# A change to a kernel

A Trainium2 kernel in raw Bass. Each change is traced through the code before it is run; then its result is given, and at the end why.

## The inputs

From the reference program:

~~~python
kernel_name = 'mk_vit_tower_cls_d4_tok_img256_r4_d806f5'
~~~

The reference program's inputs, by name, type and shape:

~~~text
x: float32 [8, 1, 1024, 64]
cls_tok: float32 [1, 1, 64]
L0_tok_d_gamma_batched: float32 [1024, 1024]
L0_tok_Wq: float32 [64, 64]
L0_tok_bq: float32 [64]
L0_tok_Wk: float32 [64, 64]
L0_tok_bk: float32 [64]
L0_tok_Wv: float32 [64, 64]
L0_tok_bv: float32 [64]
L0_tok_Wo: float32 [64, 64]
L0_tok_bo: float32 [64]
L0_tok_prelu_a: float32 []
L0_attn_Wq: float32 [64, 256]
L0_attn_Wkv: float32 [64, 512]
L0_attn_Wout: float32 [256, 64]
L0_attn_bout: float32 [64]
L0_attn_Wg: float32 [64, 256]
L0_attn_bg: float32 [256]
L0_attn_lq1: float32 [16]
L0_attn_lk1: float32 [16]
L0_attn_lq2: float32 [16]
L0_attn_lk2: float32 [16]
L0_attn_ln_gamma: float32 [32]
L0_attn_ln_beta: float32 [32]
L0_ffn_attention_mask: float32 [8, 1, 1, 1024]
L0_ffn_wr: float32 [64, 1]
L0_ffn_br: float32 [1]
L0_ffn_w1: float32 [64, 256]
L0_ffn_b1: float32 [256]
L0_ffn_w2: float32 [256, 64]
L0_ffn_b2: float32 [64]
L1_attn_Wq_comp: float32 [64, 64]
L1_attn_Wkv_comp: float32 [64, 64]
L1_attn_Wqc: float32 [64, 48]
L1_attn_Wqr: float32 [64, 16]
L1_attn_Wkc: float32 [64, 48]
L1_attn_Wkr: float32 [64, 16]
L1_attn_Wv: float32 [64, 64]
L1_ffn_weight: float32 [1, 8, 64, 64]
L1_ffn_proj_w: float32 [8, 64]
L1_ffn_proj_b: float32 [8]
L1_ffn_scale: float32 [1, 1, 64]
L2_attn_qkv_w: float32 [64, 192]
L2_attn_qkv_b: float32 [192]
L2_attn_proj_w: float32 [64, 64]
L2_attn_proj_b: float32 [64]
L2_attn_rpb_table: float32 [127, 8]
L2_ffn_Wg: float32 [64, 8]
L2_ffn_bg: float32 [8]
L2_ffn_W1: float32 [8, 64, 256]
L2_ffn_b1: float32 [8, 256]
L2_ffn_W2: float32 [8, 256, 64]
L2_ffn_b2: float32 [8, 64]
L3_attn_Wq: float32 [64, 64]
L3_attn_Wk: float32 [64, 64]
L3_attn_Wv: float32 [64, 64]
L3_ffn_ln1_w: float32 [64]
L3_ffn_ln2_w: float32 [64]
L3_ffn_wq: float32 [64, 64]
L3_ffn_wk: float32 [32, 64]
L3_ffn_wv: float32 [32, 64]
L3_ffn_wo: float32 [64, 64]
L3_ffn_router_w: float32 [8, 64]
L3_ffn_w1: float32 [8, 170, 64]
L3_ffn_w2: float32 [8, 64, 170]
L3_ffn_w3: float32 [8, 170, 64]
~~~

## The kernel

This version passes the check below. Parts that the changes do not touch are left out, as marked.

~~~python
import math
from contextlib import ExitStack, contextmanager
import concourse.bass as bass
from concourse import mybir
B, T0, D = 8, 1024, 64
T = T0 + 1
PT, NT = 114, 9
TP = PT * NT
NC, CW = 3, 342
TPB = 8
LAMBDA_INIT = 0.8 - 0.6 * math.exp(-0.3)
CAPACITY = T // 2 - 1
NEG = -1e30
RPB = 127
RPB0 = T - 1 - (RPB - 1)
SPLITS_Q = (0, 0, 0, 1, 1, 2)
SPLITS_K = (0, 1, 2, 0, 1, 0)
LAST = 9
def build(nc, A, scratch, out, stop_after=LAST):
# ... lines 20 to 27 stand in the diff
    def step(*names):
        used = pool_sems[0:len(names)]
        with nc.Block() as block:
            yield (block, *used)
        nc.all_engine_barrier(sems_to_clear=range(used[0].num, used[-1].num + 1))
    def chain(eng, sem):
        count = [0]
        def link(ins):
            count[0] += 1
            ins.then_inc(sem, 1)
            eng.wait_ge(sem, count[0])
        return link
    with stack:
        PS = stack.enter_context(nc.psum_tensor("PS", [128, 8, 512], fp32))
        ident = sb("ident", [128, 128])
        ident_bf = sb("ident_bf", [128, 128], bf16)
        flip = sb("flip", [PT, PT])
# ... lines 45 to 57 left out
        bias_q = sb("bias_q", [PT, 2, 8, RPB])
        bias_k = sb("bias_k", [PT, 2, 8, 128])
        wsign = sb("wsign", [24, 64 * 64], bf16)
        W = {}
# ... lines 62 to 72 left out
        lam = sb("lam", [PT, 8])
# ... lines 74 to 83 left out
        sq = sb("sq", [PT, NT, D])
        stat = sb("stat", [PT, 4, 72])
        xT = sb("xT", [65, TP])
# ... lines 87 to 114 stand in the diff
            return ap.unsqueeze(2).to_broadcast([ap.shape[0], ap.shape[1], n])
        loads = [(W["tWq"][0:64, :], A["L0_tok_Wq"]), (W["tWq"][64:65, :], A["L0_tok_bq"]),
                 (W["tWk"][0:64, :], A["L0_tok_Wk"]), (W["tWk"][64:65, :], A["L0_tok_bk"]),
# ... lines 118 to 143 left out
        for part in range(3):
# ... lines 145 to 147 left out
            def _(sp):
                for dst, src in loads:
                    sp.dma_start(dst, src).then_inc(weights_loaded, 16)
                sp.wait_ge(weights_loaded, 16 * len(loads))
# ... lines 152 to 178 left out
        with step("made", "raised", "loaded", "stored") as (block, made, raised, loaded, stored):
# ... lines 180 to 191 left out
            def _(dve):
# ... lines 193 to 198 left out
                dve.wait_ge(loaded, 32)
                link(nc.vector.tensor_scalar(table[:, 1:1 + RPB], raw[:, 0:RPB], raw[:, RPB - 1:RPB], None, ALU.subtract))
                link(nc.vector.tensor_scalar(flipped[:, 227:227 + RPB], raw[:, RPB:2 * RPB], raw[:, RPB - 1:RPB], None, ALU.subtract))
                link(nc.vector.tensor_scalar_mul(ln_g[:, :], ln_g[:, :], 1.0 - LAMBDA_INIT))
                link(nc.vector.tensor_scalar_mul(ln_b[:, :], ln_b[:, :], 1.0 - LAMBDA_INIT))
                link(nc.vector.memset(wr_b[:, :], 1.0))
                link(nc.vector.tensor_tensor(fold[:, :], ident[:, 0:D], ident[:, D:2 * D], ALU.add))
# ... lines 206 to 212 stand in the diff
                nc.scalar.activation(lam[:, 2:4], lam[:, 0:2], ACT.Exp).then_inc(raised, 1)
        with step("loaded", "split") as (block, loaded, split):
            whole = FB[0:24, :, :].rearrange("p a n -> p (a n)")
            @block.sync
            def _(sp):
                for half in range(2):
                    for part in range(3):
                        sp.dma_start(P[8 * part:8 * part + 8, half, 0:1024], A["L1_ffn_weightT"][:, 2048 * half:2048 * half + 1024]).then_inc(loaded, 16)
                        sp.dma_start(FA[8 * part:8 * part + 8, half, 0:1024], A["L1_ffn_weightT"][:, 2048 * half + 1024:2048 * half + 2048]).then_inc(loaded, 16)
                for tile in range(2):
                    for head in range(8):
                        q0 = 227 - PT * tile
                        sp.dma_start(bias_q[:, tile, head, :], diagonal(scr_t, 1, head, q0, RPB)).then_inc(loaded, 16)
                        k0 = 1 + T - 1 - PT * (7 + tile)
# ... lines 227 to 229 left out
            def _(dve):
                dve.wait_ge(loaded, 16 * (12 + 32))
                link = chain(dve, split)
                for q, buf in enumerate((P[0:24, 0, 0:1024], FA[0:24, 0, 0:1024], P[0:24, 1, 0:1024], FA[0:24, 1, 0:1024])):
                    dst = wsign[:, 1024 * q:1024 * q + 1024]
# ... lines 235 to 298 left out
        def feature_products(groups, terms, consume, on="vector"):
            with step("product", "consumed") as (block, product, consumed):
                through_banks(block, product, consumed, feature_banks(groups, terms, consume), on)
        def token_products(width, terms, consume, on="vector"):
            with step("product", "consumed") as (block, product, consumed):
                through_banks(block, product, consumed, token_banks(width, terms, consume), on)
        def tile(ap, t):
            return ap[:, PT * t:PT * t + PT]
        def chunk(ap, c):
            return ap[:, CW * c:CW * c + CW]
# ... lines 309 to 325 left out
                def _(pool):
                    pool.wait_ge(variance, 1)
                    nc.gpsimd.tensor_tensor(stat[:, 0, 0:NT], stat[:, 3, 0:NT], minus_half[:, :], ALU.pow).then_inc(rstd, 1)
        def to_features(src, rows, dst, pad=True, scale=None):
# ... lines 330 to 355 left out
        def store_stacked(x, rows, groups, scr, splits, scale=1.0, beside=()):
            flat = x[0:rows, 0:groups, :].rearrange("p g n -> p (g n)")
            P1, P2, P3 = (parts[0:rows, s, 0:groups * TP] for s in range(3))
            with step("linked", "stored", "product", "consumed") as (block, linked, stored, product, consumed):
# ... lines 360 to 371 left out
                def _(sp):
                    count = 0
                    for slot, part in sorted(enumerate(splits), key=lambda sp_: sp_[1]):
                        sp.wait_ge(linked, (0, 1, 3, 4)[part + 1] + (scale != 1.0))
                        for g in range(groups):
                            sp.dma_start(scr.rearrange("h r s n -> (h r) s n")[rows * g:rows * g + rows, slot, :],
# ... lines 378 to 590 stand in the diff
            with step("masked") as (block, masked):
                @block.vector
                def _(dve):
                    nc.vector.tensor_scalar_mul(ap, ap, real_row[:, :]).then_inc(masked, 1)
# ... lines 595 to 597 left out
                def _(pool):
                    nc.gpsimd.memset(ap, 1.0).then_inc(done, 1)
        def experts(count, hidden, func, w1_of, b1_of, w3_of, w2_of, b2_all):
            F = hidden // 2
            K = 65 if b1_of else 64
            n_loads = 3 + bool(b1_of) + bool(w3_of)
            gate_rows = gates[:, :, :].rearrange("p t n -> p (t n)")
            first = (w1, gate_rows[0:65, 0:512].rearrange("p (a n) -> p a n", a=2))
# ... lines 606 to 609 left out
            def load(sp, e, turn, sem):
# ... lines 611 to 621 left out
                def _(pe):
                    nc.tensor.transpose(PS[0:count * NT, 0, 0:PT], wd[:, 0:count, :].rearrange("p e t -> p (e t)"), ident[0:PT, 0:PT]).then_inc(transposed, 1)
                @block.vector
                def _(dve):
                    dve.wait_ge(transposed, 1)
                    nc.vector.tensor_copy(wd_rows[0:count * NT, :], PS[0:count * NT, 0, 0:PT]).then_inc(copied, 1)
# ... lines 628 to 697 left out
                def _(act):
                    for c in (0, 2):
                        nc.scalar.activation(chunk(FA[:, 0], c), PS[:, 5 + c, 0:CW], ACT.Copy).then_inc(copied, 1)
                @block.vector
                def _(dve):
                    nc.vector.tensor_copy(chunk(FA[:, 0], 1), PS[:, 6, 0:CW]).then_inc(copied, 1)
# ... lines 704 to 736 left out
                def _(act):
                    act.wait_ge(shift_ready, 1)
                    nc.scalar.activation(raised_, shifted, ACT.Exp).then_inc(raised, 1)
# ... lines 740 to 746 left out
                def _(sp):
                    sp.dma_start(x_tok[:, :, :], A["x"].rearrange("b o (t p) d -> b (o p) t d", p=128)[b]).then_inc(loaded, 16)
                    sp.dma_start(hT[:, 0:1], A["cls_tok"]).then_inc(loaded, 16)
# ... lines 750 to 756 left out
                def _(act):
                    act.wait_ge(transposed, 1)
                    nc.scalar.activation(xT[0:64, 0:T0].rearrange("p (a n) -> p a n", a=2), PS[0:64, 0:2, :], ACT.Copy).then_inc(copied, 1)
                @block.gpsimd
                def _(pool):
                    nc.gpsimd.memset(hT[:, T:TP], 0.0).then_inc(padded, 1)
                    pool.wait_ge(padded, 1)
                    nc.gpsimd.memset(q65[64:65, :], 1.0).then_inc(padded, 1)
# ... lines 765 to 774 left out
                def _(act):
                    for n, dst in enumerate((q, k)):
                        act.wait_ge(product, 2 * n + 2)
                        nc.scalar.activation(dst.rearrange("p (a n) -> p a n", a=2), PS[0:64, 2 * n:2 * n + 2, :], ACT.Copy).then_inc(copied, 1)
                @block.vector
                def _(dve):
                    dve.wait_ge(product, 5)
                    nc.vector.tensor_copy(vt[:, :, :], PS[:, 4, :].rearrange("p (t d) -> p t d", d=D)).then_inc(copied, 1)
# ... lines 783 to 808 left out
                def _(act):
                    act.wait_ge(summed, 8)
                    for c in range(2):
                        nc.scalar.activation(ret[0:64, 512 * c:512 * c + 512], PS[64 * c:64 * c + 64, 6 + c, :], ACT.Copy).then_inc(copied, 1)
            with step("product", "linked") as (block, product, linked):
                @block.tensor
                def _(pe):
                    for c in range(2):
                        last = nc.tensor.matmul(PS[0:64, c, :], W["tWo"][:, :], ret[:, 512 * c:512 * c + 512], start=True, stop=True)
                    last.then_inc(product, 1)
# ... lines 819 to 828 left out
                def _(pe):
                    for t in range(NT):
                        last = nc.tensor.transpose(PS[0:PT, t // TPB, D * (t % TPB):D * (t % TPB) + D], tile(hT, t), ident[0:64, 0:64])
                    last.then_inc(transposed, 1)
# ... lines 833 to 840 left out
        def differential_attention():
# ... lines 842 to 849 left out
            to_values = token_banks(256, lambda t: [(tile(x64, t), W["aWv"][:, :])], lambda t0, t1, tiles: nc.scalar.activation(
                v[:, t0:t1, :, 0:32], tiles.rearrange("p t (h n) -> p t h n", n=32), ACT.Copy))
            to_gates = token_banks(256, lambda t: [(tile(xT, t), W["aWg"][:, :])],
                                   lambda t0, t1, tiles: nc.scalar.activation(gates[:, t0:t1, :], tiles, ACT.Sigmoid))
# ... lines 854 to 868 stand in the diff
                @block.vector
                def _(dve):
                    link = chain(dve, linked)
                    link(nc.vector.reduce_sum(stat[:, 0, :], a3, AX.X))
# ... lines 873 to 876 left out
                    nc.vector.tensor_scalar(stat[:, 3, :], stat[:, 2, :], 1.0 / 32, 1e-5, ALU.mult, ALU.add).then_inc(variance, 1)
# ... lines 878 to 884 left out
                def _(act):
                    act.wait_ge(variance, 1)
                    nc.scalar.activation(stat[:, 2, :], stat[:, 3, :], ACT.Sqrt).then_inc(deviation, 1)
# ... lines 888 to 894 left out
                def _(pe):
                    for c in range(NC):
                        last = nc.tensor.matmul(PS[0:PT, c, 0:CW], wr_b[:, :], chunk(xT, c), start=True, stop=True)
                    last.then_inc(product, 1)
                @block.scalar
                def _(act):
                    act.wait_ge(product, 1)
                    nc.scalar.activation(wb.rearrange("p (c n) -> p c n", n=CW), PS[0:PT, 0:3, 0:CW], ACT.Copy).then_inc(copied, 1)
# ... lines 903 to 921 left out
        def rotate(dst, main, swapped, rows, table, x, scale=1.0):
# ... lines 923 to 952 left out
                def _(dve):
                    dve.wait_ge(transposed, 1)
                    nc.vector.tensor_copy(q65[64:65, :].rearrange("p (c n) -> p c n", n=CW), PS[0:1, 0:3, 0:CW]).then_inc(copied, 1)
# ... lines 956 to 1022 left out
        def binary_experts():
# ... lines 1024 to 1030 left out
                def _(act):
                    for half in range(2):
                        nc.scalar.activation(signs[64 * half:64 * half + 64, :], xT[0:64, :], ACT.Sign).then_inc(signed, 1)
            pairs = D // 2
            with step("mixed", "signed", "multiplied", "summed", "scaled") as (block, mixed, signed, multiplied, summed, scaled):
# ... lines 1036 to 1063 left out
                def _(dve):
                    for n, (o, c) in enumerate(units):
                        dve.wait_ge(signed, n + 1)
                        if n >= SLOTS:
                            dve.wait_ge(summed, n - SLOTS + 1)
                        nc.vector.tensor_tensor(prb[:, CW * (n % SLOTS):CW * (n % SLOTS) + CW], sgb[:, CW * (n % SLOTS):CW * (n % SLOTS) + CW],
                                                chunk(signs, c), ALU.mult).then_inc(multiplied, 1)
                    dve.wait_ge(summed, len(units))
                    nc.vector.tensor_scalar_mul(q65[0:64, :].rearrange("p (c n) -> p c n", n=CW), PS[0:64, 0:3, 0:CW], bscale[:, :]).then_inc(scaled, 1)
            token_products(64, lambda t: [(tile(q65[0:64], t), ident[0:64, 0:64])], add_to_h)
        def relative_attention():
            normed()
# ... lines 1076 to 1091 stand in the diff
            normed()
            route_top2(W["rWg"][:, :], 65, False)
            experts(8, 256, ACT.Gelu, lambda e: A["L2_ffn_W1"][e], lambda e: A["L2_ffn_b1"][e], None,
                    lambda e: A["L2_ffn_W2"].rearrange("e (g p) n -> e p g n", g=2)[e], A["L2_ffn_b2"])
        def column_attention():
# ... lines 1097 to 1103 left out
            with step("scores", "maxed", "raised", "divided", "summed", "linked") as (block, scores, maxed, raised, divided, summed, linked):
                def banks(j):
                    return NC if j == 0 else j // 3 + 1
                def O(t):
                    return PS[0:PT, 6 + t // TPB, D * (t % TPB):D * (t % TPB) + D]
                @block.tensor
                def _(pe):
                    def weigh(j):
# ... lines 1112 to 1150 left out
                def _(act):
                    for j in range(NT):
                        b0, nb = 3 * (j % 2), banks(j)
                        act.wait_ge(maxed, j + 1)
                        if j >= 2:
                            act.wait_ge(summed, j - 1)
                        nc.scalar.activation(P[0:PT, j % 2, 0:CW * nb].rearrange("p (c n) -> p c n", n=CW), PS[0:PT, b0:b0 + nb, 0:CW], ACT.Exp,
                                             bias=negmax[:, 1, j:j + 1], scale=0.125, accum_out=stat[:, 0, j:j + 1]).then_inc(raised, 1)
        def grouped_block():
            normalise(h[:, :, :], xn[:, :, :], True, 1e-5)
            normalise(xn[:, :, :], tmp[:, :, 0:64], False, 1e-6)
            to_features([tmp[:, :, 0:64]], 64, [xT[0:64, :]], scale=rms1[:, :])
            x64 = xT[0:64]
# ... lines 1164 to 1179 stand in the diff
            with step("added") as (block, added):
                @block.vector
                def _(dve):
                    nc.vector.tensor_tensor(h[:, :, :], h[:, :, :], xn[:, :, :], ALU.add).then_inc(added, 1)
# ... lines 1184 to 1202 left out
    base = scr[which, head]
# ... lines 1204 to 1232 left out
    half = lambda n: np.arange(n) ^ 8
# ... lines 1234 to 1251 left out
def kernel(**inputs):
# ... lines 1253 to 1258 left out
    for name, a in _layout(inputs).items():
        arrays["in_" + name] = a
        A[name] = nc.dram_tensor("in_" + name, a.shape, _mybir.dt.from_np(a.dtype), kind="ExternalInput").ap()
# ... lines 1262 to 1271 left out
~~~

## The check

Each version is built for the chip and then run in the instruction-level simulator with its race detector on. The run must end, and the outputs must be finite and agree with the reference within bounds. A version can fail by a data race, a semaphore race, a deadlock, NaN or inf, wrong values, a read of memory that it has not written, or a refusal by the build. The simulator fills memory that was never written with NaN and refuses most reads of bytes that still belong to an earlier tile. The race detector takes semaphore waits and drains, with what follows from them, as order. Queue order serves between TensorE's matmuls and transposes, except in the row-tile case below; on another engine it does not order a compute instruction's write after an earlier compute instruction's read, whatever the distance. It also counts as data races, when nothing orders them, two engines on one PSUM bank and 32-partition quadrant, reads included; two matmuls from different row tiles of one tiling mode into one bank and quadrant; and two Pool instructions in which different Q7 cores both read or both write the same 16 partitions, the cores being counted from each operand's start partition. A wait on an engine's compute instruction covers its earlier compute instructions. Most reads of SBUF or PSUM bytes last written under another tensor's name are refused, padding included.

## Change 1, to the kernel above

~~~diff
--- before.py
+++ after.py
@@ -20,8 +20,8 @@
     fp32, bf16 = mybir.dt.float32, mybir.dt.bfloat16
     ALU, ACT, AX = mybir.AluOpType, mybir.ActivationFunctionType, mybir.AxisListType
     stack = ExitStack()
-    pool_sems = [stack.enter_context(nc.semaphore(f"step_{n}")) for n in range(15)]
-    assert pool_sems[-1].num - pool_sems[0].num == 14
+    pool_sems = [stack.enter_context(nc.semaphore(f"step_{n}")) for n in range(19)]
+    assert pool_sems[-1].num - pool_sems[0].num == 18
     def sb(name, shape, dt=fp32):
         return stack.enter_context(nc.sbuf_tensor(name, shape, dt))
     @contextmanager
@@ -87,28 +87,32 @@
         FA = sb("FA", [128, 2, TP])
         FB = sb("FB", [128, 2, TP])
         parts = sb("parts", [128, 3, 2 * TP], bf16)
-        qk = [(sb("q_pair0", [128, 2, TP], bf16), sb("k_pair0", [128, 2, TP], bf16)),
+        pair_buffers = [(sb("q_pair0", [128, 2, TP], bf16), sb("k_pair0", [128, 2, TP], bf16)),
               tuple(parts[:, s, :].rearrange("p (u n) -> p u n", u=2) for s in (0, 1)),
               tuple(FB[:, s, :].bitcast(bf16).rearrange("p (u n) -> p u n", u=2) for s in (0, 1))]
         vv = sb("vv", [PT, NT, 8 * 33])
         P = sb("P", [128, 4, TP])
         att = sb("att", [PT, NT, 256])
         att_rows = att[:, :, :].rearrange("p t n -> p (t n)")
+        att_pairs = att_rows.bitcast(bf16)
+        pair_buffers.append(tuple(att_pairs[:, 2 * TP * s:2 * TP * s + 2 * TP].rearrange("p (u n) -> p u n", u=2) for s in (0, 1)))
         q65, k65 = att_rows[0:65, 0:TP], att_rows[0:65, TP:2 * TP]
         gates = sb("gates", [PT, NT, 256])
         tmp = sb("tmp", [PT, NT, 256])
-        negmax = sb("negmax", [PT, 2, NT])
-        partmax = sb("partmax", [PT, 2 * NT, NC])
-        mparts = sb("mparts", [2 * NT, 3, PT], bf16)
+        negmax = sb("negmax", [PT, 2, 12])
+        partmax = sb("partmax", [PT, 2 * 4 * 3 * NC])
+        mparts = sb("mparts", [12, 6, PT], bf16)
         wd = sb("wd", [PT, 8, NT])
-        vpair = sb("vpair", [PT, 2, NT, 33])
-        stat_rows = sb("stat_rows", [2 * NT, PT])
+        stat_rows = sb("stat_rows", [12, 2, PT])
         w1 = sb("w1", [65, 2, 256])
         w2 = sb("w2", [128, 2, D])
         b2 = sb("b2", [8, D])
         routing_rows = tmp[0:8 * NT, 0, 0:PT]
         lg = sb("lg", [PT, 5, NT, 8])
         cmp8 = tmp[:, :, 0:64].rearrange("p t (a b) -> p t a b", b=8)
+        wide_tiles = [rows[0:PT, CW * n:CW * n + CW] for rows, count in (
+            (P[:, :, :].rearrange("p a n -> p (a n)"), 12), (gates[:, :, :].rearrange("p t n -> p (t n)"), 6),
+            (tmp[:, :, :].rearrange("p t n -> p (t n)"), 6)) for n in range(count)]
         x_tok = FB[:, 0, 0:8 * D].rearrange("p (t d) -> p t d", d=D)
         scr_qa, scr_ka, scr_qb, scr_kb, scr_qc, scr_kc, scr_t, scr_w = scratch
         def bcast(ap, n):
@@ -206,7 +210,8 @@
                 link(nc.vector.tensor_scalar_mul(wr_b[:, :], wr_b[:, :], W["wr"][:, :]))
                 dve.wait_ge(raised, 1)
                 link(nc.vector.tensor_tensor(lam[:, 4:5], lam[:, 3:4], lam[:, 2:3], ALU.subtract))
-                link(nc.vector.tensor_scalar_add(lam[:, 5:6], lam[:, 4:5], -LAMBDA_INIT))
+                link(nc.vector.tensor_scalar_add(lam[:, 7:8], lam[:, 4:5], -LAMBDA_INIT))
+                link(nc.vector.memset(lam[:, 6:7], 1.0))
             @block.scalar
             def _(act):
                 act.wait_ge(made, 4)
@@ -378,213 +383,245 @@
                                          parts[0:rows, part, TP * g:TP * g + TP]).then_inc(stored, 16)
                             count += 1
                     sp.wait_ge(stored, 16 * count)
-        def attention_step(K, causal, bias, width, shared, maxima_of, values_of, before, load_next, combine):
-            units_a = [(u, t, c) for u in range(2) for t in range(NT) for c in range(t // 3 + 1 if causal else NC)] if maxima_of else []
-            units_b = [(j, c, u) for j in range(NT) for c in range(j // 3 if causal else 0, NC) for u in range(2)] if values_of else []
-            groups = units_b[::2]
-            BANKS_B, BANKS_A = 2, 3
-            BATCH = 2 if causal or width > 32 else 4
-            AHEAD = 6
-            LAG = 3
-            def summed_before(j):
-                return sum(g[0] <= j for g in groups)
-            def ring(j, u, c):
-                first = (j % 2 * 2 + u) * TP + CW * c
-                return P[0:PT, :, :].rearrange("p a n -> p (a n)")[:, first:first + CW]
-            def place(u):
-                return 64 * u
-            with step("scores_a", "taken", "scores_b", "raised", "summed", "copied", "max_ready", "max_transposed", "max_split",
-                      "max_stored", "out_transposed", "linked", "combined", "values_ready", "next_loaded") as (
-                    block, scores_a, taken, scores_b, raised, summed, copied, max_ready, max_transposed, max_split,
-                    max_stored, out_transposed, linked, combined, values_ready, next_loaded):
+        sums = FA[:, 0, 0:2 * CW].rearrange("p (a n) -> p a n", a=2)
+        def stacked_attention(nh, d, scr_q, scr_k, shared_keys, width, values_stride, shared_values, causal, bias, pair_buffers, ring_tiles, combine):
+            K = 6 * d
+            G = 4 if width <= 32 else 2
+            CS = 128 // G
+            pairs, NG = nh // 2, nh // G
+            ppg = G // 2
+            stages = [(g, c) for g in range(NG) for c in range(NC)]
+            NS = len(stages)
+            def n_keys(c):
+                return 3 * c + 3 if causal else NT
+            units_a = [(s, u, t, kc) for s, (g, c) in enumerate(stages) for u in range(G) for t in range(3 * c, 3 * c + 3)
+                       for kc in range(c + 1 if causal else NC)]
+            units_b = [(s, j, u) for s, (g, c) in enumerate(stages) for j in range(n_keys(c)) for u in range(G)]
+            first = [0]
+            for g, c in stages:
+                first.append(first[-1] + G * n_keys(c))
+            NA, NV = len(units_a), len(units_b)
+            assert NA == NV == first[-1]
+            LATE_M, LATE_X, READY = 2 * G, 5 * G, (4 if G == 2 else 3) * G
+            BATCH = 3
+            R = len(ring_tiles) // G
+            def lead(v):
+                points = [(first[s] - READY, first[s + 1] + LATE_M) for s in range(NS)]
+                past = [p for p in points if p[0] <= v]
+                x0, y0 = past[-1]
+                if len(past) == NS:
+                    return y0 + v - x0
+                x1, y1 = points[len(past)]
+                return y0 + (y1 - y0) * (v - x0) // (x1 - x0)
+            turns = []
+            seen_a = 0
+            for v in range(NV + 1):
+                for s in range(NS):
+                    if seen_a < first[s + 1] + LATE_M <= lead(v):
+                        turns.append((first[s + 1] + LATE_M, v, 0, s))
+                for s in range(NS):
+                    if first[s + 1] + LATE_X == v or (v == NV and first[s + 1] + LATE_X > NV):
+                        turns.append((lead(v), v, 1, s))
+                seen_a = lead(v)
+            assert len(turns) == 2 * NS
+            def turn_of(kind, s):
+                return [t[2:] for t in turns].index((kind, s))
+            def operands(s, u):
+                h = stages[s][0] * G + u
+                q, k = pair_buffers[(h // 2) % len(pair_buffers)]
+                return q[:, h % 2, :], k[:, h % 2, :], h
+            def ring(m, u):
+                return ring_tiles[(m % R) * G + u]
+            def accumulator(s, u, rows):
+                return PS[CS * u:CS * u + rows, 6 + s % 2, 0:CW]
+            rows_out = 32 if G == 4 else width
+            TB = 5
+            neg = negmax[:, :, :].rearrange("p a (b n) -> p a b n", n=3)
+            part = partmax[:, :].rearrange("p (a b t n) -> p a b t n", a=2, t=3, n=NC)
+            with step("scores_a", "taken", "scores_b", "raised", "summed", "max_ready", "turn_full", "turn_free",
+                      "max_split", "max_stored", "sums_copied", "linked", "pool_linked", "ones_written", "loaded_0", "loaded_1", "loaded_2", "loaded_3") as (
+                    block, scores_a, taken, scores_b, raised, summed, max_ready, turn_full, turn_free,
+                    max_split, max_stored, sums_copied, linked, pool_linked, ones_written, *loaded):
+                slots = len(pair_buffers)
+                base = K // 32 * 32
                 @block.sync
                 def _(sp):
-                    if load_next:
-                        load_next(sp, next_loaded)
-                        sp.wait_ge(next_loaded, 16 * 4)
-                    if maxima_of:
-                        q = maxima_of[0]
-                        sp.wait_ge(max_split, 1)
+                    def load(p):
+                        q, k = pair_buffers[p % slots]
                         for u in range(2):
-                            for part in range(3):
-                                sp.dma_start(q[K + part:K + part + 1, u, :].rearrange("o (t n) -> o t n", n=PT),
-                                             mparts[NT * u:NT * u + NT, part, :]).then_inc(max_stored, 16)
-                        sp.wait_ge(max_stored, 16 * 6)
+                            sp.dma_start(k[0:K, u, :], scr_k.rearrange("h r s n -> h (r s) n")[p if shared_keys else p * 2 + u]).then_inc(loaded[p % slots], 16)
+                            sp.dma_start(q[0:K, u, :], scr_q.rearrange("h r s n -> h (r s) n")[p * 2 + u]).then_inc(loaded[p % slots], 16)
+                    for p in range(min(slots, pairs)):
+                        sp.wait_ge(ones_written, p + 1)
+                        load(p)
+                    for s, (g, c) in enumerate(stages):
+                        if c == 1 and g >= 1 and ppg * (g - 1) + slots < pairs:
+                            sp.wait_ge(scores_b, first[3 * g])
+                            for p in range(ppg):
+                                load(ppg * (g - 1) + slots + p)
+                        sp.wait_ge(max_split, s + 1)
+                        if s:
+                            sp.wait_ge(max_stored, 16 * 3 * G * s)
+                        for u in range(G):
+                            q = operands(s, u)[0]
+                            for x in range(3):
+                                sp.dma_start(q[K + x:K + x + 1, CW * c:CW * c + CW].rearrange("o (t n) -> o t n", n=PT),
+                                             mparts[3 * u:3 * u + 3, 3 * (s % 2) + x, :]).then_inc(max_stored, 16)
+                    sp.wait_ge(max_stored, 16 * 3 * G * NS)
                 @block.gpsimd
                 def _(pool):
-                    if values_of:
-                        v, i = values_of[3:5]
-                        for u in range(1 if shared else 2):
-                            nc.gpsimd.tensor_copy(vpair[:, u, :, 0:width], v(i, u)).then_inc(values_ready, 1)
+                    for p in range(min(slots, pairs)):
+                        nc.gpsimd.memset(pair_buffers[p][1][base:base + 32, :, :], 1.0).then_inc(ones_written, 1)
+                    for s in range(NS):
+                        rows = stat_rows[0:3 * G, s % 2, :]
+                        p1, p2, p3 = (mparts[0:3 * G, 3 * (s % 2) + x, :] for x in range(3))
+                        pool.wait_ge(turn_free, 1 + turn_of(0, s))
+                        if s >= 2:
+                            pool.wait_ge(max_stored, 16 * 3 * G * (s - 1))
+                        nc.gpsimd.tensor_copy(p1, rows).then_inc(pool_linked, 1)
+                        pool.wait_ge(pool_linked, 3 * s + 1)
+                        nc.gpsimd.tensor_tensor(rows, rows, p1, ALU.subtract).then_inc(pool_linked, 1)
+                        pool.wait_ge(pool_linked, 3 * s + 2)
+                        nc.gpsimd.tensor_copy(p2, rows).then_inc(pool_linked, 1)
+                        pool.wait_ge(pool_linked, 3 * s + 3)
+                        nc.gpsimd.tensor_tensor(p3, rows, p2, ALU.subtract).then_inc(max_split, 1)
                 @block.tensor
                 def _(pe):
+                    have = set()
+                    def landed(s, u):
+                        p = stages[s][0] * ppg + u // 2
+                        if p not in have:
+                            have.add(p)
+                            pe.wait_ge(loaded[p % slots], 64 * (p // slots + 1))
                     def query_major(n):
-                        u, t, c = units_a[n]
-                        q, k, heads = maxima_of[0:3]
-                        if n >= BANKS_A:
-                            pe.wait_ge(taken, n - BANKS_A + 1)
-                        o = PS[0:PT, BANKS_B + n % BANKS_A, :]
-                        masked = causal and c == t // 3
-                        biased = bias and t < 2 and c == 2
-                        last = nc.tensor.matmul(o[:, 0:CW], tile(q[0:K, u], t), chunk(k[0:K, u], c), start=True, stop=not (masked or biased))
+                        s, u, t, kc = units_a[n]
+                        landed(s, u)
+                        if n >= 3:
+                            pe.wait_ge(taken, n - 2)
+                        q, k, h = operands(s, u)
+                        o = PS[0:PT, 2 + n % 3, :]
+                        masked = causal and kc == t // 3
+                        biased = bias and t < 2 and kc == 2
+                        last = nc.tensor.matmul(o[:, 0:CW], tile(q[0:K], t), chunk(k[0:K], kc), start=True, stop=not (masked or biased))
                         if masked:
                             r = PT * (t % 3)
                             last = nc.tensor.matmul(o[:, r:CW], ident_bf[0:PT, 0:PT], mask_q[:, 0:CW - r], start=False, stop=True)
                         if biased:
                             k0 = RPB0 - 2 * CW
-                            last = nc.tensor.matmul(o[:, k0:k0 + RPB], flip[:, :], bias_q[:, t, heads[u], :], start=False, stop=True)
+                            last = nc.tensor.matmul(o[:, k0:k0 + RPB], flip[:, :], bias_q[:, t, h, :], start=False, stop=True)
                         last.then_inc(scores_a, 1)
                     def key_major(n):
-                        j, c, u = units_b[n]
-                        q, k, heads, v, i = values_of
-                        if n >= BANKS_B:
-                            pe.wait_ge(raised, n - BANKS_B + 1)
-                        o = PS[0:PT, n % BANKS_B, :]
+                        s, j, u = units_b[n]
+                        c = stages[s][1]
+                        if n == first[s]:
+                            pe.wait_ge(max_stored, 16 * 3 * G * (s + 1))
+                        if n >= 2:
+                            pe.wait_ge(raised, n - 1)
+                        q, k, h = operands(s, u)
+                        o = PS[0:PT, n % 2, :]
                         masked = causal and c == j // 3
                         biased = bias and j >= 7 and c == 0
-                        last = nc.tensor.matmul(o[:, 0:CW], tile(k[0:K + 3, u], j), chunk(q[0:K + 3, u], c), start=True, stop=not (masked or biased))
+                        last = nc.tensor.matmul(o[:, 0:CW], tile(k[0:K + 3], j), chunk(q[0:K + 3], c), start=True, stop=not (masked or biased))
                         if masked:
                             r = PT * (j % 3)
                             last = nc.tensor.matmul(o[:, 0:r + PT], ident_bf[0:PT, 0:PT], mask_k[:, CW - PT - r:CW], start=False, stop=True)
                         if biased:
-                            last = nc.tensor.matmul(o[:, 0:128], flip[:, :], bias_k[:, j - 7, heads[u], :], start=False, stop=True)
+                            last = nc.tensor.matmul(o[:, 0:128], flip[:, :], bias_k[:, j - 7, h, :], start=False, stop=True)
                         last.then_inc(scores_b, 1)
-                    def weigh(g):
-                        if g == 0:
-                            pe.wait_ge(values_ready, 1 if shared else 2)
-                            if before is not None:
-                                pe.wait_ge(combined, 2)
-                        j, c, _ = groups[g]
-                        pe.wait_ge(raised, 2 * g + 2)
-                        for u in range(2):
-                            p0 = place(u)
-                            last = nc.tensor.matmul(PS[p0:p0 + width, 5 + c, 0:CW], vpair[:, 0 if shared else u, j, 0:width], ring(j, u, c),
-                                                    start=(j == 0), stop=(j == (3 * c + 2 if causal else NT - 1)))
+                    def weigh(m):
+                        s, j, _ = units_b[G * m]
+                        pe.wait_ge(raised, G * m + G)
+                        if j == 0 and s >= 2:
+                            pe.wait_ge(sums_copied, s - 1)
+                        for u in range(G):
+                            h = stages[s][0] * G + u
+                            v = h // 2 if shared_values else h
+                            last = nc.tensor.matmul(accumulator(s, u, rows_out), vv[:, j, values_stride * v:values_stride * v + rows_out], ring(m, u),
+                                                    start=(j == 0), stop=(j == n_keys(stages[s][1]) - 1))
                         last.then_inc(summed, 1)
-                    def transpose_sums():
-                        for t in range(NT):
-                            last = nc.tensor.transpose(PS[0:PT, 5 + t // 3, 97 * (t % 3):97 * (t % 3) + 97], tile(sums, t), ident[0:97, 0:97])
-                        last.then_inc(out_transposed, 1)
-                    def transpose_maxima():
-                        pe.wait_ge(max_ready, 1)
-                        nc.tensor.transpose(PS[0:2 * NT, 3, 0:PT], negmax[:, :, :].rearrange("p u t -> p (u t)"), ident[0:PT, 0:PT]).then_inc(max_transposed, 1)
-                    a = g = 0
-                    if not maxima_of and not values_of:
-                        transpose_sums()
-                    for n in range(len(units_b)):
-                        key_major(n)
-                        while a < min(len(units_a), (n + 1) * AHEAD // 4):
+                    def transpose_maxima(s, turn):
+                        pe.wait_ge(max_ready, s + 1)
+                        if turn:
+                            pe.wait_ge(turn_free, turn)
+                        nc.tensor.transpose(PS[0:3 * G, TB, 0:PT], negmax[:, s % 2, 0:3 * G], ident[0:PT, 0:PT]).then_inc(turn_full, 1)
+                    def transpose_sums(s, turn):
+                        pe.wait_ge(sums_copied, s + 1)
+                        if turn:
+                            pe.wait_ge(turn_free, turn)
+                        high = 128 if G == 4 else 97
+                        for t in range(3):
+                            last = nc.tensor.transpose(PS[0:PT, TB, 128 * t:128 * t + high], sums[0:high, s % 2, PT * t:PT * t + PT], ident[0:high, 0:high])
+                        last.then_inc(turn_full, 1)
+                    a = turn = m = 0
+                    for v in range(NV + 1):
+                        while a < min(NA, lead(v)) or (turn < 2 * NS and turns[turn][1] == v):
+                            if turn < 2 * NS and turns[turn][1] == v and (a >= min(NA, turns[turn][0])):
+                                (transpose_sums if turns[turn][2] else transpose_maxima)(turns[turn][3], turn)
+                                turn += 1
+                                continue
                             query_major(a)
                             a += 1
-                        if n == 1 and before is not None:
-                            transpose_sums()
-                        if maxima_of and n == min(4 * len(units_a) // AHEAD + 3, len(units_b) - 1):
-                            transpose_maxima()
-                        while n % BATCH == BATCH - 1 and 2 * g + 2 + LAG <= n:
-                            weigh(g)
-                            g += 1
-                    for g in range(g, len(groups)):
-                        weigh(g)
-                    if not values_of:
-                        for a in range(a, len(units_a)):
-                            query_major(a)
-                        if maxima_of:
-                            transpose_maxima()
-                def copy_sums(eng, u):
-                    whole = sums[64 * u:64 * u + width]
-                    for c in range(NC):
-                        eng.wait_ge(summed, max(n for n, g in enumerate(groups) if g[1] == c) + 1)
-                        dst, src = chunk(whole, c), PS[place(u):place(u) + width, 5 + c, 0:CW]
-                        (nc.scalar.activation(dst, src, ACT.Copy) if u == 0 else nc.vector.tensor_copy(dst, src)).then_inc(copied, 1)
+                        if v < NV:
+                            key_major(v)
+                        unit = (v + 1) // G
+                        if v < NV and (v + 1) % G == 0 and unit % BATCH == 1:
+                            while m < unit - 1:
+                                weigh(m)
+                                m += 1
+                        if v == NV - 1:
+                            while m < NV // G:
+                                weigh(m)
+                                m += 1
                 @block.scalar
                 def _(act):
-                    for n, (j, c, u) in enumerate(units_b):
+                    def copy_sums(s):
+                        act.wait_ge(summed, first[s + 1] // G)
+                        if s >= 2:
+                            act.wait_ge(turn_free, 1 + turn_of(1, s - 2))
+                        if G == 4:
+                            nc.scalar.activation(sums[:, s % 2, :], PS[:, 6 + s % 2, 0:CW], ACT.Copy).then_inc(sums_copied, 1)
+                        else:
+                            nc.scalar.activation(sums[0:width, s % 2, :], accumulator(s, 0, width), ACT.Copy)
+                            nc.scalar.activation(sums[CS:CS + width, s % 2, :], accumulator(s, 1, width), ACT.Copy).then_inc(sums_copied, 1)
+                    copied = 0
+                    for n, (s, j, u) in enumerate(units_b):
                         act.wait_ge(scores_b, n + 1)
-                        if j >= 2:
-                            act.wait_ge(summed, summed_before(j - 2))
-                        nc.scalar.activation(ring(j, u, c), PS[0:PT, n % BANKS_B, 0:CW], ACT.Exp).then_inc(raised, 1)
-                    if values_of:
-                        copy_sums(act, 0)
-                @block.vector
-                def _(dve):
-                    link, read = chain(dve, linked), chain(dve, combined)
-                    def combine_before(u):
-                        if u == 0:
-                            dve.wait_ge(out_transposed, 1)
-                        combine(link, read, before[-1], u, PS[0:PT, 5:8, 0:3 * 97].rearrange("p a (b n) -> p a b n", n=97)[:, :, :, 64 * u:64 * u + width])
-                    after = {2: 0, 5: 1} if units_a else {}
-                    if before is not None and not units_a:
-                        combine_before(0)
-                        combine_before(1)
-                    for n, (u, t, c) in enumerate(units_a):
+                        m = n // G
+                        if m >= R and u == 0:
+                            act.wait_ge(summed, m - R + 1)
+                        nc.scalar.activation(ring(m, u), PS[0:PT, n % 2, 0:CW], ACT.Exp).then_inc(raised, 1)
+                        if copied < NS - 1 and n + 1 == first[copied + 1] + 3 * G:
+                            copy_sums(copied)
+                            copied += 1
+                    for s in range(copied, NS):
+                        copy_sums(s)
+                @block.vector
+                def _(dve):
+                    link = chain(dve, linked)
+                    def negate(s):
+                        n_kc = stages[s][1] + 1 if causal else NC
+                        dve.wait_ge(taken, first[s + 1])
+                        nc.vector.tensor_reduce(neg[:, s % 2, 0:G, :], part[:, s % 2, 0:G, :, 0:n_kc], AX.X, ALU.max, negate=True).then_inc(max_ready, 1)
+                    def take_turn(n):
+                        _, _, kind, s = turns[n]
+                        dve.wait_ge(turn_full, n + 1)
+                        if kind == 0:
+                            if s >= 2:
+                                dve.wait_ge(max_split, s - 1)
+                            nc.vector.tensor_copy(stat_rows[0:3 * G, s % 2, :], PS[0:3 * G, TB, 0:PT]).then_inc(turn_free, 1)
+                        else:
+                            combine(dve, link, *stages[s], PS[0:PT, TB, 0:384].rearrange("p (t u n) -> p t u n", t=3, u=G), (turn_free, n + 1))
+                    turn = 0
+                    for n, (s, u, t, kc) in enumerate(units_a):
                         dve.wait_ge(scores_a, n + 1)
-                        nc.vector.tensor_reduce(partmax[:, NT * u + t, c:c + 1], PS[0:PT, BANKS_B + n % BANKS_A, 0:CW], AX.X, ALU.max).then_inc(taken, 1)
-                        if before is not None and n in after:
-                            combine_before(after[n])
-                    if maxima_of:
-                        dve.wait_ge(taken, len(units_a))
-                        nc.vector.tensor_reduce(negmax[:, :, :].rearrange("p u t -> p (u t)"), partmax[:, :, :], AX.X, ALU.max, negate=True).then_inc(max_ready, 1)
-                        dve.wait_ge(max_transposed, 1)
-                        rows = PS[0:2 * NT, 3, 0:PT]
-                        p1, p2, p3 = (mparts[:, s, :] for s in range(3))
-                        rest = stat_rows[:, :]
-                        link(nc.vector.tensor_copy(p1, rows))
-                        link(nc.vector.tensor_tensor(rest, rows, p1, ALU.subtract))
-                        link(nc.vector.tensor_copy(p2, rest))
-                        nc.vector.tensor_tensor(p3, rest, p2, ALU.subtract).then_inc(max_split, 1)
-                    if values_of:
-                        copy_sums(dve, 1)
-        sums = FA[0:97, 0, :]
-        def stacked_attention(nh, d, scr_q, scr_k, shared_keys, width, shared_values, causal, bias, combine):
-            K = 6 * d
-            pairs = nh // 2
-            def v_of(i, u):
-                n = nh // 2 if shared_values else nh
-                heads = vv[:, :, 0:n * width].rearrange("p t (h n) -> p h t n", n=width)
-                return heads[:, i if shared_values else i * 2 + u]
-            def load(sp, i, turn, sem):
-                q, k = qk[turn % 3]
-                for u in range(2):
-                    sp.dma_start(q[0:K, u, :], scr_q.rearrange("h r s n -> h (r s) n")[i * 2 + u]).then_inc(sem, 16)
-                    sp.dma_start(k[0:K, u, :], scr_k.rearrange("h r s n -> h (r s) n")[i if shared_keys else i * 2 + u]).then_inc(sem, 16)
-            with step("ones_written", "cleared", "loaded") as (block, ones_written, cleared, loaded):
-                base = K // 32 * 32
-                @block.gpsimd
-                def _(pool):
-                    nc.gpsimd.memset(qk[1][1][base:base + 32, :, :], 1.0).then_inc(cleared, 1)
-                @block.vector
-                def _(dve):
-                    nc.vector.memset(qk[0][1][base:base + 32, :, :], 1.0).then_inc(ones_written, 1)
-                    nc.vector.memset(qk[2][1][base:base + 32, :, :], 1.0).then_inc(cleared, 1)
-                    nc.vector.memset(FA[0:97, 0, :], 0.0).then_inc(cleared, 1)
-                    nc.vector.memset(partmax[:, :, :], NEG).then_inc(cleared, 1)
-                @block.sync
-                def _(sp):
-                    sp.wait_ge(ones_written, 1)
-                    load(sp, 0, 0, loaded)
-                    sp.wait_ge(loaded, 16 * 4)
-            def run(place, i=None, following=None):
-                looped = i is not None
-                if not looped:
-                    i, following = place, place + 2
-                def side(n):
-                    if looped or 0 <= i + n < pairs:
-                        return (*qk[(place + n) % 3], [(i + n) * 2, (i + n) * 2 + 1], v_of, i + n)
-                loads = looped or following < pairs
-                attention_step(K, causal, bias, width, shared_values, side(1), side(0), side(-1),
-                               (lambda sp, sem: load(sp, following, place + 2, sem)) if loads else None, combine)
-            run(-1)
-            run(0)
-            turns = 2 if pairs == 8 else 0
-            if turns:
-                with nc.Fori(0, turns) as turn:
-                    run(1, turn * 3 + 1, turn * 3 + 3)
-                    run(2, turn * 3 + 2, turn * 3 + 4)
-                    run(3, turn * 3 + 3, turn * 2 + 5)
-            for i in range(1 + 3 * turns, pairs + 1):
-                run(i)
-        def nine(ap):
-            return ap.rearrange("p (a b) n -> p a b n", b=3) if len(ap.shape) == 3 else ap.rearrange("p (a b) -> p a b", b=3)
+                        nc.vector.tensor_reduce(part[:, s % 2, u, t % 3, kc:kc + 1], PS[0:PT, 2 + n % 3, 0:CW], AX.X, ALU.max).then_inc(taken, 1)
+                        if n + 1 == first[s + 1]:
+                            negate(s)
+                        while turn < 2 * NS and turns[turn][0] + 2 <= n + 1:
+                            take_turn(turn)
+                            turn += 1
+                    for turn in range(turn, 2 * NS):
+                        take_turn(turn)
         def over(ap, n):
             return ap.unsqueeze(3).to_broadcast([*ap.shape, n])
         def mask_pad_values(ap):
@@ -854,15 +891,15 @@
             store_stacked(FA, 128, 2, scr_qa, SPLITS_Q, scale=0.25, beside=project("aWk", FB) + to_values)
             store_stacked(FB, 128, 2, scr_ka, SPLITS_K, beside=to_gates)
             mask_pad_values(vv[:, NT - 1, :])
-            def combine(link, read, i, u, O):
-                rec, half = nine(stat[:, u, 0:NT]), nine(tmp[:, :, 32 * u:32 * u + 32])
+            def combine(dve, link, g, c, O, free):
+                rec = stat[:, 0, 0:6].rearrange("p (t u) -> p t u", u=2)
+                halves = tmp[:, 0, 0:192].rearrange("p (t u n) -> p t u n", u=2, n=32)
                 link(nc.vector.reciprocal(rec, O[:, :, :, 32]))
-                if u:
-                    link(nc.vector.tensor_scalar_mul(rec, rec, lam[:, 5:6]))
-                read(nc.vector.tensor_tensor(half, O[:, :, :, 0:32], over(rec, 32), ALU.mult))
-                if u:
-                    link(nc.vector.tensor_tensor(att[:, :, :].rearrange("p t (i n) -> p i t n", n=32)[:, i], tmp[:, :, 0:32], tmp[:, :, 32:64], ALU.add))
-            stacked_attention(16, 16, scr_qa, scr_ka, False, 33, True, False, False, combine)
+                link(nc.vector.tensor_tensor(rec, rec, lam[:, 6:8].unsqueeze(1).to_broadcast([PT, 3, 2]), ALU.mult))
+                nc.vector.tensor_tensor(halves, O[:, :, :, 0:32], over(rec, 32), ALU.mult).then_inc(free[0], 1)
+                dve.wait_ge(*free)
+                nc.vector.tensor_tensor(att[:, 3 * c:3 * c + 3, 32 * g:32 * g + 32], halves[:, :, 0, :], halves[:, :, 1, :], ALU.add)
+            stacked_attention(16, 16, scr_qa, scr_ka, False, 33, 33, True, False, False, pair_buffers[0:3], wide_tiles[0:12], combine)
             with step("linked", "variance", "deviation") as (block, linked, variance, deviation):
                 a3 = att[:, :, :].rearrange("p t (h n) -> p (t h) n", n=32)
                 t3 = tmp[:, :, :].rearrange("p t (h n) -> p (t h) n", n=32)
@@ -1076,16 +1113,17 @@
             feature_products(2, lambda g, c: [(W["qkv"][:, 64 * g:64 * g + 64], chunk(xT, c))],
                              copy_chunk([FA[0:64, 0, :], FB[0:64, 0, :]], 64), on="scalar")
             store_stacked(FA, 64, 1, scr_qb, SPLITS_Q, scale=8 ** -0.5)
-            v = vv[:, :, 0:72].rearrange("p t (h n) -> p t h n", n=9)
+            v = vv[:, :, 0:256].rearrange("p t (h n) -> p t h n", n=32)
             set_ones(v[:, :, :, 8:9])
             store_stacked(FB, 64, 1, scr_kb, SPLITS_K, beside=token_banks(64, lambda t: [(tile(xT, t), W["qkv"][:, 128:192])],
                 lambda t0, t1, tiles: nc.scalar.activation(v[:, t0:t1, :, 0:8], tiles.rearrange("p t (h n) -> p t h n", n=8), ACT.Copy)))
-            mask_pad_values(vv[:, NT - 1, 0:72])
-            def combine(link, read, i, u, O):
-                rec = nine(stat[:, u, 0:NT])
+            mask_pad_values(vv[:, NT - 1, 0:256])
+            def combine(dve, link, g, c, O, free):
+                rec = stat[:, 0, 0:12].rearrange("p (t u) -> p t u", u=4)
+                heads = sq[:, 3 * c:3 * c + 3, 32 * g:32 * g + 32].rearrange("p t (u n) -> p t u n", n=8)
                 link(nc.vector.reciprocal(rec, O[:, :, :, 8]))
-                read(nc.vector.tensor_tensor(nine(sq[:, :, :].rearrange("p t (h n) -> p h t n", n=8)[:, i * 2 + u]), O[:, :, :, 0:8], over(rec, 8), ALU.mult))
-            stacked_attention(8, 8, scr_qb, scr_kb, False, 9, False, False, True, combine)
+                nc.vector.tensor_tensor(heads, O[:, :, :, 0:8], over(rec, 8), ALU.mult).then_inc(free[0], 1)
+            stacked_attention(8, 8, scr_qb, scr_kb, False, 9, 32, False, False, True, pair_buffers, wide_tiles, combine)
             to_features([sq], 64, [xT[0:64, :]], pad=False)
             token_products(64, lambda t: [(tile(xT, t), W["wproj"][:, :])], add_to_h)
         def erf_experts():
@@ -1164,16 +1202,17 @@
             rotate(FA[0:64, 0, :], W["fq"][:, :], W["fqs"][:, :], 64, 2, x64)
             store_stacked(FA, 64, 1, scr_qc, SPLITS_Q, scale=0.25)
             rotate(FA[0:32, 0, :], W["fk"][:, :], W["fks"][:, :], 32, 2, x64)
-            v = vv[:, :, 0:34].rearrange("p t (h n) -> p t h n", n=17)
+            v = vv[:, :, 0:64].rearrange("p t (h n) -> p t h n", n=32)
             set_ones(v[:, :, :, 16:17])
             store_stacked(FA, 32, 1, scr_kc, SPLITS_K, beside=token_banks(32, lambda t: [(tile(x64, t), W["fv"][:, :])],
                 lambda t0, t1, tiles: nc.scalar.activation(v[:, t0:t1, :, 0:16], tiles.rearrange("p t (h n) -> p t h n", n=16), ACT.Copy)))
-            mask_pad_values(vv[:, NT - 1, 0:34])
-            def combine(link, read, i, u, O):
-                rec = nine(stat[:, u, 0:NT])
+            mask_pad_values(vv[:, NT - 1, 0:64])
+            def combine(dve, link, g, c, O, free):
+                rec = stat[:, 0, 0:12].rearrange("p (t u) -> p t u", u=4)
+                heads = sq[:, 3 * c:3 * c + 3, 64 * g:64 * g + 64].rearrange("p t (u n) -> p t u n", n=16)
                 link(nc.vector.reciprocal(rec, O[:, :, :, 16]))
-                read(nc.vector.tensor_tensor(nine(sq[:, :, :].rearrange("p t (h n) -> p h t n", n=16)[:, i * 2 + u]), O[:, :, :, 0:16], over(rec, 16), ALU.mult))
-            stacked_attention(4, 16, scr_qc, scr_kc, True, 17, True, True, False, combine)
+                nc.vector.tensor_tensor(heads, O[:, :, :, 0:16], over(rec, 16), ALU.mult).then_inc(free[0], 1)
+            stacked_attention(4, 16, scr_qc, scr_kc, True, 17, 32, True, True, False, pair_buffers[0:2], wide_tiles, combine)
             to_features([sq], 64, [xT[0:64, :]], pad=False)
             token_products(64, lambda t: [(tile(x64, t), W["fo"][:, :])],
                            lambda t0, t1, tiles: nc.vector.tensor_tensor(xn[:, t0:t1, :], xn[:, t0:t1, :], tiles, ALU.add))
~~~

### Trace

1. The hunks in order.
 - The step semaphore pool grows from 15 to 19.
 - `pair_buffers` gains a fourth pair, a bf16 view of `att`. `negmax`, `partmax`, `mparts` and `stat_rows` are reshaped, `vpair` goes, and `wide_tiles` lists 24 ring tiles over `P`, `gates` and `tmp`.
 - `lam[:, 6:8]` replaces `lam[:, 5:6]`.
 - `attention_step` and its loop become one `stacked_attention`. It uses PSUM banks 0-1 (key-major scores), 2-4 (query-major scores), 5 (`TB`, transposes) and 6-7 (weighted sums). Turns on bank 5 pass through `turn_full` and `turn_free`.
 - Three `combine` functions and calls change: differential (16 heads, G=2), relative (8 heads, G=4) and grouped (4 heads, G=4, causal). The value strides of the relative and grouped calls change with them.

2. Space and counts. The step takes 14 named semaphores plus 4 `loaded`, 18 of 19. `P` is 4·1026 = 4104 = 12·342 columns, and `gates` and `tmp` hold 2304 ≥ 6·342 = 2052. `att` as bf16 has 4608 columns against 4·1026 = 4104. SBUF shrinks: `vpair` frees 2376 bytes per partition, while the reshaped tensors add 24 + 72 + 684 + 456 bytes. This closes.

3. Is every operand written first? For G=2, `sums[0:97]` includes rows 33-63, which no copy writes, and the old memset of `FA` is gone. `store_stacked(FA, 128, 2, ...)` consumed all 128 rows of `FA`, so those bytes were written under that name. They only reach transpose columns 33-63, which `O[:, :, :, 0:32]` and column 32 of each 64-wide block never read. For G=4 all four 32-row blocks are written by `rows_out = 32`. Columns 9-31 of each relative value block depend on earlier writes of `vv`; the calling order is left out, although the differential values use 8·33 = 264 columns of the same tensor. In the causal form `negate` reads only `0:n_kc`, exactly what the reductions wrote.

4. PSUM scores. `pe.wait_ge(taken, n - 2)` frees bank `2 + n % 3`, and `pe.wait_ge(raised, n - 1)` frees bank `n % 2`. The accumulators start in quadrants 32u or 64u, and the Trainium skill's PSUM page says a first matmul clears bits only in the quadrants it writes, so the heads of one bank do not clear each other. Bank 6 is reused at stage 2 behind `sums_copied` ≥ 1. No overlap is left.

5. Ring. For G=2 with 12 tiles, R=6. Before Act writes unit m it needs `summed` ≥ m−5. PE weighs at units 1, 4, 7, ..., up to unit−2, so when key unit m starts, everything up to m−4 at least has been issued. Act's `copy_sums(0)` waits for `summed` ≥ 9, and PE weighs units below 9 when unit = 10, before Act stalls at 12 units. No stall here.

6. DMA side. Key stage s waits `max_stored` ≥ 48G(s+1), and SP waits for all earlier stages before issuing the next. Reloading slot (g−1)%3 waits `scores_b >= first[3 * g]`, which covers the earlier TensorE readers. That closes.

7. Turn schedule, differential call: G=2, NC=3, `n_keys` = 9, so `first[s]` = 18s, NS=24, NA=432. `LATE_M` = 4, `LATE_X` = 10, `READY` = 8. The points are (18s−8, 18s+22), so `lead(v)` = v+30. The turns come out as:
 - maxima 0: position 22, v=0 (`lead(0)` = 30);
 - maxima 1: position 40, v=10;
 - maxima 2: position first[3]+4 = 58, entered when `lead(v)` first reaches 58, which is v=28 (`lead(27)` = 57);
 - sums 0: v = first[1]+10 = 28, position `lead(28)` = 58.
 So turns 2 and 3 are (58, 28, 0, 2) and (58, 28, 1, 0): same v, same position.

8. Can PE and DVE both move on there? At v=28, PE issues queries until a = 58. Then `a >= min(NA, turns[turn][0])` holds and it runs `transpose_maxima(2, 2)`. That needs `max_ready` ≥ 3, given by `negate(2)` at query 54, and `turn_free` ≥ 2. Turn 1 is taken at query 42, so both are met. `turn` becomes 3 and `continue` returns to the while test. `turns[3][1] == v` and a = 58 ≥ 58, so PE goes straight to `transpose_sums(0, 3)`, which executes `pe.wait_ge(turn_free, 3)`. No query is issued between.

9. Who supplies `turn_free` = 3? Only DVE's turn 2, the `stat_rows` copy. DVE enters it in `while turn < 2 * NS and turns[turn][0] + 2 <= n + 1`, which needs n+1 ≥ 60. DVE must first execute `dve.wait_ge(scores_a, n + 1)` for n = 58 and n = 59, that is `scores_a` = 59 and 60. PE has issued 58 queries and its next one stands behind the `turn_free` wait in program order. After n=57 the test is 60 ≤ 58, false. DVE therefore waits for scores 59 while PE waits for turn 2.

10. Could something break the cycle? The post-loop `for turn in range(turn, 2 * NS)` is reached only after all 432 queries. No other engine increments `turn_free` or `scores_a`: Act increments `raised` and `sums_copied`, and Pool increments `ones_written`, `pool_linked` and `max_split`. PE's query-ahead loop stops at `lead(28)` = 58 anyway. The cycle holds on every schedule.

11. The other calls. Relative, G=4: stages of 36, `READY` 12, so sums 0 falls at v=56 and maxima 2 at v=60, positions 4 apart; the `+ 2` is satisfied. In the causal call, maxima 0 and 1 sit at 20 and 44, and from maxima 2 at position 80 every turn lies past NA=72, so DVE reaches it after its loop. Only the differential call has a tie.

12. Weighing. Steps 2 to 6 show no race or illegal operand on printed lines. `combine` re-reads of `stat` and `tmp` are ordered by `turn_full`, `link` and the wait on `free`. Steps 7 to 10 give a certain circular wait at v=28 of differential attention, between PE on `turn_free` 3 and DVE on `scores_a` 59. The forecast is a deadlock.

Verdict before the run: it deadlocks (chance of passing: 4 in 100).

### Result

The version deadlocked.

~~~text
DeadlockException: Deadlock detected!
simulate(): machine quiescent with 42 timeline(s) still parked — deadlock:
  core 0 I-1292: parked on SemWait { wait: SyncWait { sync_type: semaphore, id: 108, ant_name: Some("step_8"), wait_mode: sem_ge_imm, wait_value: Some(3), wait_reg: None }, receive_overhead_ns: 0 }
  core 0 I-1515: parked on SemWait { wait: SyncWait { sync_type: semaphore, id: 107, ant_name: Some("step_7"), wait_mode: sem_ge_imm, wait_value: Some(3), wait_reg: None }, receive_overhead_ns: 8 }
  core 0 I-1931: parked on SemWait { wait: SyncWait { sync_type: semaphore, id: 107, ant_name: Some("step_7"), wait_mode: sem_ge_imm, wait_value: Some(3), wait_reg: None }, receive_overhead_ns: 29 }
~~~

## Trying a fix

Step 9 found it. The printed `step_7` (`turn_free`) waits for 3 fit PE's `transpose_sums(0, 3)` and Pool's stage 2; `step_8` (`max_split`) 3 is SP's. DVE's `scores_a` line is cut. The slip is `+ 2` in DVE's turn test; turn 2 must be taken at query 58.

~~~diff
--- before.py
+++ after.py
@@ -618,5 +618,5 @@
                         if n + 1 == first[s + 1]:
                             negate(s)
-                        while turn < 2 * NS and turns[turn][0] + 2 <= n + 1:
+                        while turn < 2 * NS and turns[turn][0] <= n + 1:
                             take_turn(turn)
                             turn += 1
~~~

DVE now enters turns 2 and 3 after query 58, exactly where PE issues them, so every later tie, 18 queries apart, closes too. DVE waits earlier for `turn_full`, but `negate(2)` precedes it at query 54, and Act's `copy_sums(0)` needs 24 keys where PE has issued 28. Relative and causal calls keep that order. The remaining risk is a race or NaN in the parts that the deadlock kept from running. Chance of passing: 83 in 100.

The patched version passed the check.

The run passed: the deadlock is gone and nothing that it hid failed in the simulator; no chip ran the patched version. The patch cures the fault and adds no wait. It gives up the two-query slack before VectorE takes a turn. In the cause, "turn 2 must be taken at query 58" is too strict: the waits allow it from query 55 to query 58, since `negate(2)` comes at query 54 and TensorE's 58th query waits for `taken` ≥ 55, and moving the tied turns apart would also do.

## Why change 1 failed

The rule comes from the code's own waits: before TensorE blocks on a turn's `turn_free`, it has to have issued every query that VectorE demands before taking that turn.

Before the change, the two kinds of transpose did not pass one bank back and forth. The sums went to banks 5 to 7 and the maxima to bank 3, each once a step, and TensorE's wait for VectorE to have read the sums, `pe.wait_ge(combined, 2)`, came only after it had issued the queries that VectorE takes first. 

A chip would hang too: the code's waits are circular, and the Trainium skill's hang page lists unsatisfiable semaphore waits as a cause.

The trace in hindsight. The forecast of a deadlock was right. Steps 7 to 9 decided it, and they hold. Step 8 passes over `pe.wait_ge(sums_copied, s + 1)`, which is met: the copy follows 24 exponentials, and 28 key-major units are issued before the turns at v=28. Step 3 leaves open whether columns 9 to 31 of the relative value blocks were written, since those lines are left out. The patched version keeps the printed lines concerned and passes, which settles that doubt as far as the simulator goes.

To carry over. When two engines replay one static list of turns under different gates, check each pair of neighbouring turns. The consumer must be able to take a turn with only the work the producer issues before it waits on that turn.
